# A change to a kernel

A Trainium2 kernel in raw Bass. Each change is traced through the code before it is run; then its result is given, and at the end why.

## The inputs

From the reference program:

~~~python
kernel_name = 'mk_gnn_resnorm_d2_gnn_r8_f4b518'
~~~

The reference program's inputs, by name, type and shape:

~~~text
x: float32 [6250, 160]
src: int32 [100000]
dst: int32 [100000]
edge_attr_10: float32 [100000, 10]
edge_attr_32: float32 [100000, 32]
edge_attr_4: float32 [100000, 4]
node_vec1: float32 [6250, 1]
L0_gnn_W1: float32 [64, 8, 64]
L0_gnn_W2: float32 [32, 8, 64]
L0_gnn_W3: float32 [64, 8, 32]
L0_gnn_W4: float32 [32, 8, 32]
L0_gnn_Wm: float32 [160, 160]
L0_gnn_bm: float32 [160]
L0_gnn_Wu: float32 [320, 160]
L0_gnn_bu: float32 [160]
L1_gnn_W_si0: float32 [64, 64]
L1_gnn_W_si1: float32 [32, 32]
L1_gnn_W_l1_0: float32 [64, 64]
L1_gnn_W_l1_1: float32 [32, 32]
L1_gnn_W_l2_00: float32 [64, 64]
L1_gnn_W_l2_10: float32 [32, 64]
L1_gnn_W_l2_01: float32 [64, 32]
L1_gnn_W_l2_11: float32 [32, 32]
L1_gnn_W_fc1: float32 [10, 100]
L1_gnn_W_fc2: float32 [100, 192]
~~~

## The kernel

This version passes the check below. Parts that the changes do not touch are left out, as marked.

~~~python
import math
from contextlib import ExitStack
import concourse.bass as bass
from concourse import mybir
F32 = mybir.dt.float32
I32 = mybir.dt.int32
BF16 = mybir.dt.bfloat16
ALU = mybir.AluOpType
ACT = mybir.ActivationFunctionType
AX = mybir.AxisListType
P = 128
NODES, EDGES = 6250, 100000
BLOCKS = 50
NODE_ROWS = BLOCKS * P
TILES = 784
PAD_NODE = NODES
CHUNK = 16
CHUNKS = TILES // CHUNK
BATCH = 4
BATCHES = TILES // BATCH
# ... lines 21 to 33 stand in the diff
S, V, D = 64, 32, 160
ROWS = 18
SLOTS = ROWS * P
LEAST = 14 * P
NB = 32
GW = NB * D
MW = D + 1
RW = D + 2
UW = 384
COPIES = 4
EPS = 1e-5
# ... lines 45 to 51 left out
    def step(self, ins):
        self.n += 1
        return ins.then_inc(self.sem, 1)
    def settle(self):
        self.eng.wait_ge(self.sem, self.base + self.n)
    def link(self, ins):
        self.step(ins)
        self.settle()
def unrolled(eng, tiles, unroll, *stages, at_body=None):
    most = max(lead for lead, _ in stages)
    for step in range(-most, 0):
        for lead, fn in stages:
            if step + lead >= 0:
                fn((step + lead) // unroll, (step + lead) % unroll)
    for step in range(tiles):
        if at_body and step % unroll == 0:
            at_body(step // unroll)
        for lead, fn in stages:
            if step + lead < tiles:
                fn((step + lead) // unroll, (step + lead) % unroll)
# ... lines 72 to 74 left out
    for step in range(-most, 0):
# ... lines 76 to 82 left out
    for step in range(loops * unroll, tiles):
# ... lines 84 to 94 left out
def build_program(nc, t, out):
    ctx = ExitStack()
    with ctx:
        def sb(name, shape, dt=F32, where=ctx):
            return where.enter_context(nc.sbuf_tensor(name, shape, dt))
# ... lines 100 to 103 left out
        def dram(name, shape):
            return nc.dram_tensor(name, shape, F32).ap()
        v = Shared()
        v.sb, v.ps, v.sem = sb, ps, sem
        v.products = dram("products", (NODE_ROWS, GW))
        v.sums0 = [dram(f"sums0_{r}", (TABLE_ROWS, MW)) for r in range(COPIES)]
# ... lines 110 to 115 stand in the diff
        v.batch_word = nc.dram_tensor("batch_word", (1, BATCHES + 1), I32).ap()
        v.near_rows = nc.dram_tensor("near_rows", (1, TILES * P), BF16).ap()
        v.ident = sb("ident", [P, P])
# ... lines 119 to 132 left out
        v.w_node1 = sb("w_node1", [V, 64])
        v.w_out0 = sb("w_out0", [96, S])
        v.w_out1 = sb("w_out1", [96, V])
# ... lines 136 to 142 stand in the diff
        v.before = sb("before", [P, P])
        v.earlier = sb("earlier", [P, CHUNK, CHUNK])
        v.held = [sb(f"held{k}", [P, FAST_BLOCKS]) for k in range(2)]
# ... lines 146 to 149 left out
        v.quarter_node = sb("quarter_node", [P, WINDOW])
        v.words = sb("words", [1, BATCHES + 1], I32)
# ... lines 152 to 158 stand in the diff
        setup_phase(nc, t, v)
# ... lines 160 to 165 stand in the diff
    with ExitStack() as local:
        sb = lambda name, shape, dt=F32: v.sb(name, shape, dt, local)
# ... lines 168 to 184 left out
        cleared = v.sem("setup_cleared", local)
# ... lines 186 to 190 left out
        with nc.Block() as block:
            @block.sync
            def _(sp):
                def load(dst, src):
                    n_loads[0] += 1
                    sp.dma_start(dst, src).then_inc(loaded, 16)
# ... lines 197 to 214 left out
                load(v.src_int[:], t["src_cols"])
                load(v.dst_int[:], t["dst_cols"])
                load(v.a_col[:], t["a_cols"])
                sp.dma_start(lengths[:], t["e10_t"].rearrange("r e -> (r e)").rearrange("(p q) -> p q", p=P)).then_inc(lengths_in, 16)
                sp.wait_ge(zeroed, 2)
                for j in range(3):
# ... lines 221 to 232 stand in the diff
                for n in range(3):
                    sp.wait_ge(split, 2 * n + 1)
                    sp.dma_start(v.length_parts[10 * n:10 * n + 10, :].rearrange("r e -> (r e)").rearrange("(p q) -> p q", p=P), parts[n][:]).then_inc(parts_out, 16)
                sp.wait_ge(cleared, 16)
                sp.wait_ge(parts_out, 48)
            @block.gpsimd
            def _(pool):
                pool.memset(v.ident[:], 0.0).then_inc(filled, 1)
# ... lines 241 to 306 left out
            def _(pe):
                pe.wait_ge(loaded, 16 * n_loads[0])
                for m, (m0, m1) in enumerate(((0, P), (P, MW))):
                    pe.matmul(psum[0:m1 - m0, m, 0:D], v.wm_t[:, 0, m0:m1], v.wu_bot[:, 0, :], start=True, stop=False)
                    last = pe.matmul(psum[0:m1 - m0, m, 0:D], v.wm_t[0:32, 1, m0:m1], v.wu_bot[0:32, 1, :],
                                     start=False, stop=True)
                last.then_inc(merged, 1)
def products_phase(nc, t, v):
    with ExitStack() as local:
# ... lines 316 to 337 left out
        with nc.Block() as block:
# ... lines 339 to 353 left out
            def _(sp):
                sp.wait_ge(blank, 2)
                sp.sem_inc(g_free, 2)
                def load(i, k):
                    b = i * 2 + k
                    sp.wait_ge(banks_full, b * 2 + 2)
                    sp.dma_start(xs[k][:], t["x_t"][0:S, bass.ds(b * P, P)]).then_inc(x_in[k], 16)
                    sp.dma_start(xv[k][:], t["x_t"][S:D, bass.ds(b * P, P)]).then_inc(x_in[k], 16)
# ... lines 362 to 410 left out
            def _(dve):
                dve.sem_inc(dve_done, 2)
                dve.sem_inc(rank_chain, 8)
                with dve.Fori(0, BLOCKS // 2) as i:
                    for k in range(2):
# ... lines 416 to 439 left out
                        at = bass.ds(b * CHUNK, CHUNK)
                        chain.step(dve.scalar_tensor_tensor(v.slot[:, at], v.bucket[:, at], float(SLOTS), place[:], ALU.mult, ALU.add))
def windows_phase(nc, t, v):
    with ExitStack() as local:
# ... lines 444 to 489 left out
        with nc.Block() as block:
# ... lines 491 to 519 left out
            def _(dve):
# ... lines 521 to 530 left out
                nodes = grid[:].rearrange("c j e -> c (j e)")
# ... lines 532 to 558 left out
                dve.tensor_tensor(near[:], grid[:], ints[:, 1, :].unsqueeze(2).broadcast_to([CHUNKS, CHUNK, P]), ALU.subtract).then_inc(near_ready, 1)
# ... lines 560 to 564 left out
                chain.link(dve.tensor_tensor(fall[:, 0:1], nodes[:, CHUNK * P - 1:], next_first[:], ALU.is_gt))
                chain.link(dve.tensor_reduce(fall[:, 1:2], falls[:, 0:CHUNK * P - 1], AX.X, ALU.max))
                chain.step(dve.tensor_tensor(fall[:, 2:3], fall[:, 0:1], fall[:, 1:2], ALU.add))
                dve.wait_ge(nodes_in, 64)
                for n in range(4):
                    chain.step(dve.tensor_scalar(junk[:, n, 0:P], edge_nodes[:, n, :], bound[:, n:n + 1], None, ALU.is_lt, ALU.add, accum_out=inside[:, n:n + 1]))
# ... lines 571 to 576 stand in the diff
                dve.wait_ge(held_summed, 1)
                chain.step(dve.tensor_scalar(misfit[:, 0:1], violations[0:FAST_BLOCKS, 16:17], float(SLOTS), 0.0, ALU.subtract, ALU.max))
                chain.link(dve.tensor_scalar(misfit[:, 1:2], violations[0:FAST_BLOCKS, 16:17], -1.0, float(LEAST), ALU.mult, ALU.add))
                chain.link(dve.tensor_scalar(misfit[:, 2:3], misfit[:, 1:2], 0.0, None, ALU.max))
                dve.tensor_tensor(misfit[:, 3:4], misfit[:, 0:1], misfit[:, 2:3], ALU.add).then_inc(misfit_ready, 1)
# ... lines 582 to 586 left out
            def _(pe):
                pe.wait_ge(counted, 1)
                pe.matmul(violations[0:FAST_BLOCKS, 16:17], v.held[BLOCKS % 2][:], v.ones[:, 0:1], start=True, stop=True).then_inc(held_summed, 1)
# ... lines 590 to 592 left out
                pe.matmul(violations[0:1, 0:1], misfit[:, 3:4], v.ones[0:FAST_BLOCKS, 0:1], start=False, stop=True).then_inc(violations_summed, 1)
# ... lines 594 to 606 left out
def layer0(nc, t, v):
    with ExitStack() as local:
        U = COPIES
        N = 4
# ... lines 611 to 616 left out
        rows = [big[:, NB * k:NB * k + NB, :] for k in range(2)]
# ... lines 618 to 663 left out
        zeroed, cleared = chunk_in
# ... lines 665 to 669 left out
        stores = [v.sem(f"n_stores{k}", local) for k in range(N)]
# ... lines 671 to 678 left out
        sums_turned = v.sem("n_sums_turned", local)
# ... lines 680 to 688 left out
        with nc.Block() as block:
            def nodes_sync(sp, fast):
                sp.sem_inc(stored, N)
                def load_rows(i, k):
                    b = i * N + k
                    if fast:
                        sp.wait_ge(agg_full, b + 1)
                        sp.dma_start(placed_rows[k], v.placed[bass.ds(b * SLOTS, SLOTS), :].rearrange("(p j) d -> p j d", p=P)).then_inc(blocks_in[k], 16)
                    else:
                        sp.wait_ge(sums_full, b + 1)
                        for r in range(COPIES):
                            sp.dma_start(tables[k][:, r, :], v.sums0[r][bass.ds(b * P, P), :]).then_inc(blocks_in[k], 16)
                def load(i, k):
                    at = bass.ds((i * N + k) * P, P)
                    sp.wait_ge(raw_chain, (i * N + k) * 3 + 1)
                    sp.dma_start(x[k][:], t["x"][at, :]).then_inc(loads[k], 16)
                    sp.dma_start(xs[k][:], t["x_t"][0:S, at]).then_inc(loads[k], 16)
# ... lines 706 to 714 stand in the diff
                def load_batch(i, h):
                    sp.wait_ge(built, i * 4 + h + 1)
                    edges = bass.ds(i * (CHUNK * P) + h * (4 * P), 4 * P)
# ... lines 718 to 725 left out
                sp.sem_inc(agg_full, N)
                nodes_sync(sp, True)
            def slow_sync(sp):
                sp.wait_ge(zeroed, 1)
                for r in range(COPIES):
                    for h in range(3):
                        sp.dma_start(v.sums0[r].rearrange("(p a) d -> p (a d)", p=P)[:, h * 17 * MW:(h + 1) * 17 * MW], flat[:, 0:17 * MW]).then_inc(cleared, 16)
# ... lines 733 to 780 left out
            def nodes_vector(dve, fast):
# ... lines 782 to 785 left out
                def select(i, k):
# ... lines 787 to 789 left out
                    for g in range(3):
                        part = slice(6 * g, 6 * g + 6)
                        last = dve.tensor_tensor(hot[k % 2][:, part, :], v.count_row[:].unsqueeze(1).broadcast_to([P, 6, P]),
# ... lines 793 to 803 left out
                def norm(i, k):
# ... lines 805 to 808 left out
                    mean, scale = stats[k][:, 6:7], stats[k][:, 10:11]
# ... lines 810 to 814 left out
                def finish(i, k):
# ... lines 816 to 823 left out
                    own = v.own[:, bass.ds(b, 1), :].rearrange("p a d -> p (a d)")
# ... lines 825 to 831 left out
            def fast_vector(dve):
                dve.memset(message[:, :, D:MW], 1.0).then_inc(ones_set, 1)
                dve.sem_inc(built, 4)
                def build(i, h):
# ... lines 836 to 843 left out
                    for j in range(WINDOW):
                        last = dve.scalar_tensor_tensor(spread[h % 2][:, j, :], p_node[h % 2][:], v.quarter_node[:, j:j + 1],
# ... lines 846 to 875 left out
            def nodes_tensor(pe, fast):
# ... lines 877 to 908 left out
                def turn_xn(i, k):
# ... lines 910 to 914 left out
                    for c in range(3):
                        last = pe.transpose(p_xn[k % 2][0:V, 1 + c, :], xn_parts[k][:, S + 32 * c:S + 32 * c + 32], v.ident[:])
                    last.then_inc(xn_full, 1)
                def outputs(i, k):
# ... lines 919 to 922 left out
                    for c in range(3):
                        last = pe.matmul(p_out[k % 2][:, 128 + 64 * c:192 + 64 * c], xn_v[k][:, c, :], v.w_node1[:], start=True, stop=True)
# ... lines 925 to 929 left out
            def fast_tensor(pe):
# ... lines 931 to 942 left out
                def expand(i, k):
# ... lines 944 to 951 left out
                    for j in range(WINDOW):
                        last = pe.matmul(p_msg[q][:, 0:D], spread[h % 2][:, j, q * P:q * P + P], windows[:, bass.ds(slot + j, 1), :].rearrange("p a b -> p (a b)"),
# ... lines 954 to 1013 left out
            def slow_scalar(act):
                with act.Fori(0, TILES // U) as i:
                    for k in range(U):
# ... lines 1017 to 1019 left out
                        act.copy(total[:, k, :], summed[k][:, 0:MW]).then_inc(totals, 1)
# ... lines 1021 to 1024 left out
def layer1_edges(nc, t, v):
    with ExitStack() as local:
# ... lines 1027 to 1034 left out
        hidden = v.sb("hidden", [100, U, P], F32, local)
        R = 10
# ... lines 1037 to 1053 stand in the diff
        msg = v.sb("e_msg", [P, U, 4, 96], F32, local)
        total = v.sb("e_total", [P, U, UW], F32, local)
# ... lines 1056 to 1059 left out
        p_bhid, p_trans, p_rad, p_acc, p_res = bank[0], bank[1], bank[2:6], bank[6:8], bank[1]
        y_in = [v.sem(f"y_in{k}", local) for k in range(Y_RING)]
        hid_full = v.sem("hid_full", local)
        hid_done = v.sem("hid_done", local)
        rad_full = v.sem("rad_full", local)
        columns = v.sem("columns", local)
        weighed = v.sem("weighed", local)
        sums_taken = v.sem("sums_taken", local)
        sums_turned = v.sem("sums_turned", local)
        turned_taken = v.sem("turned_taken", local)
        combined = v.sem("combined", local)
        added = v.sem("added", local)
# ... lines 1072 to 1074 left out
        rec_in, lengths_in = edges_in + [v.sem(f"e_rec_in{k}", local) for k in range(U, REC_RING)], scattered
# ... lines 1076 to 1082 left out
        prep_chain = columns
        hidden_psum = sums_taken
        hidden_ready = sums_turned
        sums_ready = turned_taken
        totals = combined
        scatter_done = added
# ... lines 1089 to 1094 stand in the diff
        ALL = SMALL_BLOCKS * TPB
        def block_end(fn):
            def at(i, k):
# ... lines 1098 to 1106 stand in the diff
            def fast_sync(sp):
                sp.sem_inc(hid_full, 4)
                sp.sem_inc(weighed, BODY)
                def load_block(i, q):
                    b = i * SUBS + q
                    first = sp.value_load(v.block_start[b:b + 1, :], min_val=0, max_val=TILES * P)
                    edges = bass.ds(first, BLOCK_EDGES)
# ... lines 1114 to 1120 stand in the diff
                    for h in range(TABLE_ROWS // P // 3):
                        sp.dma_start(v.sums1[r].rearrange("(p a) d -> p (a d)", p=P)[:, h * 3 * UW:(h + 1) * 3 * UW],
                                     msg[:, 0:3, :, :].rearrange("p a g c -> p (a g c)")).then_inc(cleared, 16)
                with sp.Fori(0, TILES // U) as i:
                    for k in range(U):
                        tile = i * U + k
                        sp.wait_ge(sums_ready, tile + 1)
                        sp.dma_start(attr[:, k, :], t["e4_cols"][:, bass.ds(tile, 1), :].rearrange("p a b -> p (a b)")).then_inc(edges_in[k], 16)
                        sp.dma_start(lengths[:, k, :], t["e10_t"][:, bass.ds(tile * P, P)]).then_inc(edges_in[k], 16)
                        sp.dma_start(targets[:, k, :], t["dst_rows"][bass.ds(tile, 1), :].broadcast_to([P, P])).then_inc(edges_in[k], 16)
# ... lines 1131 to 1142 left out
            def slow_gpsimd(pool):
# ... lines 1144 to 1151 left out
                def scatter(i, k):
                    pool.wait_ge(totals, i * U + k + 1)
                    pool.sem_inc(passed, 1)
                    pool.indirect_dma_start(v.sums1[k][:, :], bass.IndirectOffsetOnAxis(target_idx[k][:, 0:1], 0),
                                            total[:, k, :], None, compute_op=ALU.add).then_inc(scattered[k], 16)
# ... lines 1157 to 1163 left out
            def fast_vector(dve):
                for q in range(LENGTHS_RING):
                    dve.memset(b_lengths[q][:], 0.0).then_inc(padded, 1)
# ... lines 1167 to 1180 stand in the diff
                def tile_after(i, q):
# ... lines 1182 to 1212 stand in the diff
            def slow_vector(dve):
                dve.memset(msg[:], 0.0).then_inc(zeroed, 1)
                dve.wait_ge(cleared, CLEARS)
                dve.sem_inc(parts_dve, 2)
                def prepare(i, k):
# ... lines 1218 to 1223 left out
                    dve.tensor_copy(source_idx[k][:], v.src_int[:, bass.ds(tile, 1)]).then_inc(idx_ready, 1)
# ... lines 1225 to 1248 left out
            def fast_tensor(pe):
                pe.sem_inc(added, BODY)
                pe.sem_inc(rad_full, 2 * TPB)
                pe.sem_inc(sums_turned, 2)
                pe.sem_inc(combined, 1)
                def hide(i, k):
# ... lines 1255 to 1257 left out
                    b = i * SUBS + q
                    if c == 0:
                        pe.wait_ge(lengths_in[b % LENGTHS_RING], 48 * (b // LENGTHS_RING) + 48)
                    pe.wait_ge(hid_done, b * 2 + c + 1)
# ... lines 1262 to 1299 stand in the diff
                def hide(i, k):
                    pe.wait_ge(edges_in[k], i * 48 + 48)
                    pe.wait_ge(hidden_ready, i * U + k + 1)
                    pe.matmul(p_hid[k % 2][0:100, 0:P], v.fc1[:], lengths[:, k, :], start=True, stop=True).then_inc(hidden_psum, 1)
                def radial(i, k):
# ... lines 1305 to 1307 left out
                    pe.matmul(p_w[k % 2][:, 0:192], hidden[:, k, :], v.fc2[:], start=True, stop=True).then_inc(rad_full, 1)
# ... lines 1309 to 1318 left out
            def fast_scalar(act):
                act.sem_inc(hid_done, 1)
                act.sem_inc(sums_taken, 2)
                act.sem_inc(turned_taken, 1)
                act.wait_ge(padded, LENGTHS_RING)
                def load_lengths(b):
                    first = act.value_load(v.block_start[b:b + 1, :], min_val=0, max_val=TILES * P)
                    for n in range(3):
                        act.dma_start(b_lengths[b % LENGTHS_RING][32 * n:32 * n + 30, :], v.length_parts[:, bass.ds(first, BLOCK_EDGES)]).then_inc(lengths_in[b % LENGTHS_RING], 16)
                for b in range(LENGTHS_RING):
                    load_lengths(b)
                def rectify(i, k):
                    q, c = k // TPB, k % TPB
                    if c > 1:
                        return
                    b = i * SUBS + q
# ... lines 1335 to 1352 stand in the diff
                def rectify(i, k):
                    tile = i * U + k
                    act.wait_ge(hidden_psum, tile + 1)
                    act.wait_ge(sums_ready, tile + 1)
                    act.activation(hidden[:, k, :], p_hid[k % 2][0:100, 0:P], ACT.Relu).then_inc(hidden_ready, 1)
                def weigh(i, k):
# ... lines 1359 to 1361 left out
                    for c in range(3):
                        last = act.activation(msg[:, k, 1 + c, 0:S], prod[:, k, 1, :], ACT.Copy, scale=attr[:, k, 1 + c:2 + c])
                    last.then_inc(parts_act, 1)
                def copy_totals(i, k):
# ... lines 1366 to 1368 left out
                    act.copy(total[:, k, :], p_sum[k][:, 0:UW]).then_inc(totals, 1)
# ... lines 1370 to 1373 left out
def layer1_nodes(nc, t, v, out):
    with ExitStack() as local:
        sb = lambda name, shape: [v.sb(f"{name}{k}", shape, F32, local) for k in range(2)]
        sums, sums_t = sb("f_sums", [P, COPIES, UW]), sb("f_sums_t", [96, 512])
# ... lines 1378 to 1380 left out
        spread_ready = v.sem("f_spread_ready", local)
        root_ready = v.sem("f_root_ready", local)
        part_ready = v.sem("f_part_ready", local)
        fast_stores = v.sem("f_fast_stores", local)
        passed = v.sem("f_passed", local)
        loads = [v.sem(f"f_loads{k}", local) for k in range(2)]
        stores = [fast_stores, v.sem("f_stores1", local)]
        stored, pe_steps, act_steps = spread_ready, root_ready, part_ready
        dve_chain = v.sem("f_dve_chain", local)
        var_ready = v.sem("f_var_ready", local)
        res_ready = v.sem("f_res_ready", local)
# ... lines 1392 to 1399 stand in the diff
                    body(i, (0, 1))
                body(FULL // 2, (0,))
# ... lines 1402 to 1409 stand in the diff
                def body(i, ks):
                    for k in ks:
                        at = bass.ds((i * 2 + k) * P, P)
                        sp.wait_ge(stored, i * 2 + k + 1)
                        for r in range(COPIES):
                            sp.dma_start(sums[k][:, r, :], v.sums1[r][at, :]).then_inc(loads[k], 16)
                    for k in ks:
                        sp.wait_ge(res_ready, i * 2 + k + 1)
                        rows = P if len(ks) == 2 else NODES - FULL * P
                        sp.dma_start(out[bass.ds((i * 2 + k) * P, rows), :], res[k][0:rows, :]).then_inc(stores[k], 16)
                        sp.wait_ge(stores[k], i * 16 + 16)
# ... lines 1421 to 1427 left out
            def slow_tensor(pe):
                def body(i, ks):
                    for k in ks:
                        b = i * 2 + k
                        pe.wait_ge(loads[k], i * 16 * LOADS + 16 * LOADS)
                        for g in range(4):
                            for r in range(COPIES):
                                last = pe.matmul(p_t[k][0:96, P * g:P * g + P], sums[k][:, r, 96 * g:96 * g + 96], v.ident[:],
# ... lines 1436 to 1439 left out
                        for c in range(3):
                            last = pe.matmul(p_o[k][:, S + 32 * c:S + 32 * c + 32], sums_t[k][:, P * (c + 1):P * (c + 2)], v.w_out1[:],
# ... lines 1442 to 1447 left out
            def fast_scalar(act):
                act.wait_ge(spread_ready, 1)
                act.activation(deviation[:], variance[:], ACT.Sqrt).then_inc(root_ready, 1)
            def slow_scalar(act):
                def body(i, ks):
                    for k in ks:
                        b = i * 2 + k
                        act.wait_ge(pe_steps, b * 2 + 1)
                        act.copy(sums_t[k][:], p_t[k][0:96, :]).then_inc(act_steps, 1)
                        act.wait_ge(var_ready, b + 1)
                        act.activation(stats[k][:, 9:10], stats[k][:, 8:9], ACT.Sqrt).then_inc(act_steps, 1)
                blocks(act, body)
            @block.scalar
# ... lines 1461 to 1473 stand in the diff
                    for k in ks:
                        b = i * 2 + k
                        a = v.a_col[:, bass.ds(b, 1)]
                        chain = Chain(dve, dve_chain, b * STEPS)
                        dve.wait_ge(pe_steps, b * 2 + 2)
                        own = v.own[:, bass.ds(b, 1), :].rearrange("p a d -> p (a d)")
# ... lines 1480 to 1491 left out
def kernel(**inputs):
# ... lines 1493 to 1496 left out
    def padded(w, rows, fill=0):
        p = np.full((rows,) + w.shape[1:], fill, w.dtype)
        p[:w.shape[0]] = w
        return p
# ... lines 1501 to 1509 left out
    arrays = {
# ... lines 1511 to 1513 left out
        "src_cols": src.reshape(TILES, P).T, "dst_cols": dst.reshape(TILES, P).T,
        "dst_flat": padded(a["dst"], EB, PAD_NODE).reshape(EB, 1),
        "e32_t": e32.T,
        "e32_cols": e32.reshape(TILES, P, NB).transpose(1, 0, 2),
        "e4_cols": padded(a["edge_attr_4"], EP).reshape(TILES, P, 4).transpose(1, 0, 2),
        "e10_t": padded(a["edge_attr_10"], EB).T,
# ... lines 1520 to 1525 stand in the diff
        "w_node0": np.concatenate([a["L1_gnn_W_l1_0"], a["L1_gnn_W_si0"]], axis=1),
        "w_node1": np.concatenate([a["L1_gnn_W_l1_1"], a["L1_gnn_W_si1"]], axis=1),
        "w_out0": np.concatenate([a["L1_gnn_W_l2_00"], a["L1_gnn_W_l2_10"]]),
        "w_out1": np.concatenate([a["L1_gnn_W_l2_01"], a["L1_gnn_W_l2_11"]]),
        "fc1": a["L1_gnn_W_fc1"], "fc2": a["L1_gnn_W_fc2"],
# ... lines 1531 to 1537 left out
~~~

## The check

Each version is built for the chip and then run in the instruction-level simulator with its race detector on. The run must end, and the outputs must be finite and agree with the reference within bounds. A version can fail by a data race, a semaphore race, a deadlock, NaN or inf, wrong values, a read of memory that it has not written, or a refusal by the build. The simulator fills memory that was never written with NaN and refuses most reads of bytes that still belong to an earlier tile. The race detector takes semaphore waits and drains, with what follows from them, as order. Queue order serves between TensorE's matmuls and transposes, except in the row-tile case below; on another engine it does not order a compute instruction's write after an earlier compute instruction's read, whatever the distance. It also counts as data races, when nothing orders them, two engines on one PSUM bank and 32-partition quadrant, reads included; two matmuls from different row tiles of one tiling mode into one bank and quadrant; and two Pool instructions in which different Q7 cores both read or both write the same 16 partitions, the cores being counted from each operand's start partition. A wait on an engine's compute instruction covers its earlier compute instructions. Most reads of SBUF or PSUM bytes last written under another tensor's name are refused, padding included.

## Change 1, to the kernel above

~~~diff
--- before.py
+++ after.py
@@ -21,13 +21,15 @@
 WINDOW = 4
 SPAN = 40
 FAST_BLOCKS = -(-NODES // P)
-TPB = 5
+TPB = 6
 BLOCK_EDGES = TPB * P
 HALF = BLOCK_EDGES // 2
-SUB = 32
-SUBS = P // SUB
+SUB = 42
+SUBS = 3
+GROUP = SUBS * SUB
+GROUPS = -(-NODES // GROUP)
 TAIL = CHUNK * P
-SMALL_BLOCKS = SUBS * FAST_BLOCKS
+SMALL_BLOCKS = -(-NODES // SUB)
 MSG = 320
 TABLE_ROWS = NODE_ROWS + P
 DUMP = NODE_ROWS
@@ -110,6 +112,7 @@
         v.placed = dram("placed", (FAST_BLOCKS * SLOTS, RW))
         v.sums1 = [dram(f"sums1_{r}", (TABLE_ROWS, UW)) for r in range(COPIES)]
         v.y_table = dram("y_table", (FAST_BLOCKS * P, D))
+        v.own_table = dram("own_table", (FAST_BLOCKS * P, D))
         v.block_start = nc.dram_tensor("block_start", (2 * P, 1), I32).ap()
         v.length_parts = nc.dram_tensor("length_parts", (30, TILES * P + TAIL), BF16).ap()
         v.chunk_group = nc.dram_tensor("chunk_group", (CHUNKS + 1, 1), I32).ap()
@@ -136,7 +139,7 @@
         v.fc1 = sb("fc1", [10, 100])
         v.fc2 = sb("fc2", [100, 192])
         v.fc1_parts = sb("fc1_parts", [96, 100], BF16)
-        v.w_post = sb("w_post", [P, 384])
+        v.w_post = sb("w_post", [P, 480])
         v.slot = sb("slot", [P, BLOCKS * CHUNK], I32)
         v.local = sb("local", [P, TILES])
         v.bucket = sb("bucket", [P, BLOCKS * CHUNK])
@@ -152,7 +155,6 @@
         v.scattered_order = sb("scattered_order", [1, 1], I32)
         v.unblocked_order = sb("unblocked_order", [1, 1], I32)
         v.own = sb("own", [P, BLOCKS, D])
-        v.moments = sb("moments", [P, BLOCKS, 2])
         v.count_row = sb("count_row", [P, P])
         v.block_base = sb("block_base", [P, SMALL_BLOCKS])
         v.a_col = sb("a_col", [P, BLOCKS])
@@ -160,6 +162,9 @@
         products_phase(nc, t, v)
         windows_phase(nc, t, v)
         layer0(nc, t, v)
+        v.grouped = sb("grouped", [GROUP, GROUPS, D])
+        v.grouped_moments = sb("grouped_moments", [GROUP, GROUPS, 2])
+        v.grouped_a = sb("grouped_a", [GROUP, GROUPS])
         layer1_edges(nc, t, v)
         layer1_nodes(nc, t, v, out)
 def setup_phase(nc, t, v):
@@ -221,12 +226,15 @@
                     for i in range(3):
                         load(fc1_all[32 * j + 10 * i:32 * j + 10 * i + 10, :], t["fc1"])
                 load(v.w_post[0:S, 0:64], t["w_out0"][0:S, :])
-                load(v.w_post[S:P, 64:96], t["w_out1"][0:S, :])
-                for i in range(3):
-                    load(v.w_post[32 * i:32 * i + 32, 96 + 32 * i:128 + 32 * i], t["w_out1"][S:96, :])
-                load(v.w_post[96:128, 192:256], t["w_out0"][S:96, :])
-                load(v.w_post[0:32, 256:320], t["w_out0"][S:96, :])
-                load(v.w_post[32:64, 320:384], t["w_out0"][S:96, :])
+                load(v.w_post[64:96, 64:96], t["w_out1"][S:96, :])
+                load(v.w_post[96:128, 96:128], t["w_out1"][S:96, :])
+                load(v.w_post[0:S, 192:224], t["w_out1"][0:S, :])
+                load(v.w_post[64:96, 128:192], t["w_out0"][S:96, :])
+                load(v.w_post[0:S, 320:352], t["w_out1"][0:S, :])
+                load(v.w_post[96:128, 224:288], t["w_out0"][S:96, :])
+                load(v.w_post[0:S, 352:384], t["w_out1"][0:S, :])
+                load(v.w_post[0:32, 384:416], t["w_out1"][S:96, :])
+                load(v.w_post[0:32, 416:480], t["w_out0"][S:96, :])
                 sp.wait_ge(zeroed, 3)
                 sp.dma_start(v.placed.rearrange("(a s) d -> a s d", s=SLOTS)[:, LEAST:, :].rearrange("a (p r) d -> p a (r d)", p=P),
                              zeros[:].unsqueeze(1).broadcast_to([P, FAST_BLOCKS, TAIL_ROWS * RW // P])).then_inc(cleared, 16)
@@ -571,6 +579,7 @@
                 chain.step(dve.tensor_scalar(full_tiles[:], full_tiles[:], float(TILES - 1), float(P), ALU.min, ALU.mult))
                 chain.settle()
                 chain.link(dve.tensor_tensor(starts[:], full_tiles[:], inside[:], ALU.add))
+                chain.link(dve.tensor_scalar(starts[:], starts[:], float(EDGES), None, ALU.min))
                 dve.tensor_copy(start_int[:], starts[:, 0:2]).then_inc(start_ready, 1)
                 chain.link(dve.tensor_tensor(excess[:], starts[:, 2:4], starts[:, 0:2], ALU.subtract))
                 dve.tensor_scalar(excess[:], excess[:], float(BLOCK_EDGES), 0.0, ALU.subtract, ALU.max).then_inc(excess_ready, 1)
@@ -706,9 +715,11 @@
                     sp.dma_start(xv[k][0:96, :], t["x_t"][S:D, at]).then_inc(loads[k], 16)
                 def store(i, k):
                     sp.wait_ge(outs_ready, i * N + k + 3)
-                    sp.dma_start(v.y_table[bass.ds((i * N + k) * P, P), :], y[k][:]).then_inc(stores[k], 16)
+                    at = bass.ds((i * N + k) * P, P)
+                    sp.dma_start(v.y_table[at, :], y[k][:]).then_inc(stores[k], 16)
+                    sp.dma_start(v.own_table[at, :], v.own[:, bass.ds(i * N + k, 1), :].rearrange("p a d -> p (a d)")).then_inc(stores[k], 16)
                 def landed(i, k):
-                    sp.wait_ge(stores[k], i * 16 + 16)
+                    sp.wait_ge(stores[k], i * 32 + 32)
                     sp.sem_inc(stored, 1)
                 (unrolled if fast else skewed)(sp, FAST_BLOCKS, N, (7 if fast else 4, load_rows), (5 if fast else 4, load), (1, store), (0, landed))
             def fast_sync(sp):
@@ -1037,17 +1048,20 @@
         Y_RING = 16
         LENGTHS_RING = 4
         REC_RING = 8
+        COLUMNS = 4
         b_rec = [v.sb(f"b_rec{q}", [P, TPB, 6], I32, local) for q in range(REC_RING)]
-        b_column = [v.sb(f"b_column{q}", [P, TPB], F32, local) for q in range(4)]
+        b_column = [v.sb(f"b_column{q}", [P, TPB], F32, local) for q in range(COLUMNS)]
         b_lengths = [v.sb(f"b_lengths{q}", [96, BLOCK_EDGES], BF16, local) for q in range(LENGTHS_RING)]
         b_hidden = [v.sb(f"b_hidden{q}", [100, TPB, P], F32, local) for q in range(2)]
         f_y = v.sb("f_y", [P, Y_RING, D], F32, local)
         f_hot = v.sb("f_hot", [P, R, 4, SUB], F32, local)
-        f_msg = v.sb("f_msg", [P, R, MSG], F32, local)
-        block_sums = [v.sb(f"block_sums{q}", [P, MSG], F32, local) for q in range(2)]
-        sums_t = v.sb("sums_t", [P, 3, 4, SUBS, SUB], F32, local)
-        block_whole = v.sb("block_whole", [P, D], F32, local)
-        block_stats = v.sb("block_stats", [P, 8], F32, local)
+        f_msg = v.sb("f_msg", [P, R, 2, D], F32, local)
+        level_sums = [v.sb(f"level_sums{q}", [SUB, D], F32, local) for q in range(2)]
+        turned_sums = [v.sb(f"turned_sums{q}", [3 * SUB, D], F32, local) for q in range(2)]
+        sums_t = v.sb("sums_t", [P, 4, GROUP], F32, local)
+        last_t = v.sb("last_t", [V, 4, GROUP], F32, local)
+        block_whole = v.sb("block_whole", [GROUP, D], F32, local)
+        block_stats = v.sb("block_stats", [GROUP, 8], F32, local)
         prod = v.sb("prod", [P, U, 2, S], F32, local)
         w2e = v.sb("w2e", [P, U, V], F32, local)
         dot = v.sb("dot", [P, U, 3, V], F32, local)
@@ -1089,6 +1103,7 @@
         zeroed = v.sem("e_zeroed", local)
         cleared = v.sem("e_cleared", local)
         padded = zeroed
+        own_in = cleared
         CLEARS = 16 * COPIES * (TABLE_ROWS // P // 3)
         STEPS = 5
         BODY = SUBS * TPB
@@ -1098,9 +1113,11 @@
                 if k % TPB == TPB - 1:
                     fn(i, k // TPB, i * SUBS + k // TPB)
             return at
+        def blocks_done(i):
+            return min(i * SUBS + SUBS, SMALL_BLOCKS)
         def group_end(fn):
             def at(i, k):
-                if k == BODY - 1:
+                if i * BODY + k == blocks_done(i) * TPB - 1:
                     fn(i)
             return at
         with nc.Block() as block:
@@ -1114,7 +1131,15 @@
                     if b >= REC_RING:
                         sp.wait_ge(weighed, (b - REC_RING) * TPB + TPB + BODY)
                     sp.dma_start(b_rec[b % REC_RING][:].rearrange("p j a -> p (j a)"), t["records"][edges, :].rearrange("(p j) a -> p (j a)", p=P)).then_inc(rec_in[b % REC_RING], 16)
-                unrolled(sp, SMALL_BLOCKS, SUBS, (0, load_block))
+                for b in range(REC_RING):
+                    load_block(b // SUBS, b % SUBS)
+                last = NODES - (GROUPS - 1) * GROUP
+                sp.dma_start(v.grouped[:, 0:GROUPS - 1, :], v.own_table[0:(GROUPS - 1) * GROUP, :].rearrange("(g p) d -> p g d", p=GROUP)).then_inc(own_in, 16)
+                sp.dma_start(v.grouped[0:last, GROUPS - 1, :], v.own_table[(GROUPS - 1) * GROUP:NODES, :]).then_inc(own_in, 16)
+                sp.dma_start(v.grouped[last:GROUP, GROUPS - 1, :], v.own_table[0:GROUP - last, :]).then_inc(own_in, 16)
+                sp.dma_start(v.grouped_a[:], t["a_groups"]).then_inc(own_in, 16)
+                for b in range(REC_RING, SMALL_BLOCKS):
+                    load_block(b // SUBS, b % SUBS)
             def slow_sync(sp):
                 sp.wait_ge(zeroed, 1)
                 for r in range(COPIES):
@@ -1167,14 +1192,15 @@
                 def localise(i, q):
                     b = i * SUBS + q
                     dve.wait_ge(rec_in[b % REC_RING], 16 * (b // REC_RING) + 16)
-                    dve.tensor_scalar(b_column[q][:], b_rec[b % REC_RING][:, :, 1], v.block_base[:, bass.ds(b, 1)], None, ALU.subtract).then_inc(columns, 1)
+                    dve.tensor_scalar(b_column[b % COLUMNS][:], b_rec[b % REC_RING][:, :, 1], v.block_base[:, bass.ds(b, 1)], None, ALU.subtract).then_inc(columns, 1)
                 def select(i, k):
-                    q, j, r, tile = k // TPB, k % TPB, k % R, i * BODY + k
+                    q, j, tile = k // TPB, k % TPB, i * BODY + k
+                    b, r = i * SUBS + q, tile % R
                     if j == 0:
-                        dve.wait_ge(columns, i * SUBS + q + 1)
+                        dve.wait_ge(columns, b + 1)
                     dve.wait_ge(added, tile + BODY - R + 1)
-                    dve.scalar_tensor_tensor(f_hot[:, r, :, :], v.count_row[:, 0:SUB].unsqueeze(1).broadcast_to([P, 4, SUB]), b_column[q][:, j:j + 1],
-                                             b_rec[(i * SUBS + q) % REC_RING][:, j, 2:6].bitcast(F32).unsqueeze(2).broadcast_to([P, 4, SUB]), ALU.is_equal, ALU.mult)
+                    dve.scalar_tensor_tensor(f_hot[:, r, :, :], v.count_row[:, 0:SUB].unsqueeze(1).broadcast_to([P, 4, SUB]), b_column[b % COLUMNS][:, j:j + 1],
+                                             b_rec[b % REC_RING][:, j, 2:6].bitcast(F32).unsqueeze(2).broadcast_to([P, 4, SUB]), ALU.is_equal, ALU.mult)
                     if j == 2:
                         if tile_after(i, q) is not None:
                             localise(*tile_after(i, q))
@@ -1182,31 +1208,33 @@
                     i, q = i + (q + 1) // SUBS, (q + 1) % SUBS
                     return None if isinstance(i, int) and i * SUBS + q >= SMALL_BLOCKS else (i, q)
                 def weigh(i, k):
-                    r, tile = k % R, i * BODY + k
-                    w = p_rad[k % 4]
+                    tile = i * BODY + k
+                    r, w = tile % R, p_rad[tile % 4]
                     dve.wait_ge(y_in[tile % Y_RING], 16 * (tile // Y_RING) + 16)
                     dve.wait_ge(rad_full, tile + 2 * TPB + 1)
-                    dve.tensor_tensor(f_msg[:, r, 0:128].rearrange("p (g c) -> p g c", g=2), w[:, 0:128].rearrange("p (g c) -> p g c", g=2),
+                    dve.tensor_tensor(f_msg[:, r, :, 0:S], w[:, 0:128].rearrange("p (g c) -> p g c", g=2),
                                       f_y[:, tile % Y_RING, 0:S].unsqueeze(1).broadcast_to([P, 2, S]), ALU.mult)
-                    dve.tensor_tensor(f_msg[:, r, 128:320].rearrange("p (g i c) -> p g i c", g=2, i=3),
+                    dve.tensor_tensor(f_msg[:, r, :, S:D].rearrange("p g (i c) -> p g i c", i=3),
                                       w[:, 128:192].rearrange("p (g c) -> p g c", g=2).unsqueeze(2).broadcast_to([P, 2, 3, V]),
                                       f_y[:, tile % Y_RING, S:D].rearrange("p (i c) -> p i c", i=3).unsqueeze(1).broadcast_to([P, 2, 3, V]), ALU.mult).then_inc(weighed, 1)
                 def finish(i):
                     chain = Chain(dve, end_dve, i * 6 + 6)
-                    a = v.a_col[:, bass.ds(i, 1)]
-                    own = v.own[:, bass.ds(i, 1), :].rearrange("p a d -> p (a d)")
+                    a = v.grouped_a[:, i:i + 1]
+                    own = v.grouped[:, i, :]
                     vectors = own[:, S:D].rearrange("p (c i) -> p i c", i=3)
+                    if i == 0:
+                        dve.wait_ge(own_in, 64)
                     dve.wait_ge(combined, i + 2)
                     whole = block_whole[:, S:D].rearrange("p (c i) -> p i c", i=3)
-                    chain.step(dve.scalar_tensor_tensor(block_whole[:, 0:S], p_res[:, 0:S], a, own[:, 0:S], ALU.mult, ALU.add))
-                    chain.link(dve.scalar_tensor_tensor(whole, p_res[:, S:D].rearrange("p (i c) -> p i c", i=3), a, vectors, ALU.mult, ALU.add))
+                    chain.step(dve.scalar_tensor_tensor(block_whole[:, 0:S], p_res[0:GROUP, 0:S], a, own[:, 0:S], ALU.mult, ALU.add))
+                    chain.link(dve.scalar_tensor_tensor(whole, p_res[0:GROUP, S:D].rearrange("p (i c) -> p i c", i=3), a, vectors, ALU.mult, ALU.add))
                     dve.sem_inc(passed_dve, 1)
                     chain.step(dve.tensor_copy(own, block_whole[:]))
                     chain.link(dve.bn_stats(block_stats[:, 0:6], block_whole[:]))
                     dve.sem_inc(passed_dve, 1)
                     chain.link(dve.bn_aggr(block_stats[:, 6:8], block_stats[:, 0:6]))
                     dve.sem_inc(passed_dve, 1)
-                    chain.step(dve.tensor_copy(v.moments[:, bass.ds(i, 1), :].rearrange("p a d -> p (a d)"), block_stats[:, 6:8]))
+                    chain.step(dve.tensor_copy(v.grouped_moments[:, i, :], block_stats[:, 6:8]))
                 dve.sem_inc(end_dve, 6)
                 localise(0, 0)
                 unrolled(dve, ALL, BODY, (9, select), (8, weigh), (0, group_end(finish)))
@@ -1262,38 +1290,45 @@
                     pe.matmul(p_bhid[0:100, 0:HALF], v.fc1_parts[:], b_lengths[b % LENGTHS_RING][:, c * HALF:(c + 1) * HALF], start=True, stop=True).then_inc(hid_full, 1)
                 def radial(i, k):
                     q, j, tile = k // TPB, k % TPB, i * BODY + k
+                    b = i * SUBS + q
                     if j == 0:
-                        pe.wait_ge(hid_done, (i * SUBS + q) * 2 + 3)
+                        pe.wait_ge(hid_done, b * 2 + 3)
                     pe.wait_ge(weighed, tile + BODY - 3)
-                    pe.matmul(p_rad[k % 4][:, 0:192], b_hidden[q % 2][:, j, :], v.fc2[:], start=True, stop=True).then_inc(rad_full, 1)
+                    pe.matmul(p_rad[tile % 4][:, 0:192], b_hidden[b % 2][:, j, :], v.fc2[:], start=True, stop=True).then_inc(rad_full, 1)
                 def add_up(i, k):
-                    q, j, r, tile = k // TPB, k % TPB, k % R, i * BODY + k
+                    q, j, tile = k // TPB, k % TPB, i * BODY + k
+                    b, r = i * SUBS + q, tile % R
                     if j == 0:
-                        pe.wait_ge(sums_taken, i * SUBS + q + 1)
+                        pe.wait_ge(sums_taken, b + 1)
                     pe.wait_ge(weighed, tile + BODY + 1)
-                    pe.matmul(p_acc[q % 2][:, 0:MSG], f_hot[:, r, :, :].rearrange("p s n -> p (s n)"), f_msg[:, r, :],
-                              start=(j == 0), stop=(j == TPB - 1)).then_inc(added, 1)
+                    turned = lambda: pe.matmul(p_acc[b % 2][0:3 * SUB, D:MSG], f_hot[:, r, 1:4, :].rearrange("p s n -> p (s n)"), f_msg[:, r, 1, :],
+                                               start=(j == 0), stop=(j == TPB - 1))
+                    level = lambda: pe.matmul(p_acc[b % 2][0:SUB, 0:D], f_hot[:, r, 0, :], f_msg[:, r, 0, :], start=False, stop=False)
+                    if j == 0:
+                        turned()
+                        level().then_inc(added, 1)
+                    else:
+                        level()
+                        turned().then_inc(added, 1)
                 def turn(i, q, b):
                     pe.wait_ge(sums_taken, b + 3)
                     pe.wait_ge(turned_taken, b + 1)
                     if q == 0:
                         pe.wait_ge(end_dve, i * 6 + 2)
                     pe.sem_inc(passed_pe, 1)
-                    pe.transpose(p_trans[:, 0:128], block_sums[q % 2][:, 0:128], v.ident[:])
-                    pe.transpose(p_trans[:, 128:256], block_sums[q % 2][:, 128:256], v.ident[:])
-                    pe.transpose(p_trans[0:64, 256:384], block_sums[q % 2][:, 256:320], v.ident[:]).then_inc(sums_turned, 1)
+                    pe.transpose(p_trans[:, 0:SUB], level_sums[b % 2][:, 0:128], v.ident[0:SUB, 0:SUB])
+                    pe.transpose(p_trans[:, SUB:4 * SUB], turned_sums[b % 2][:, 0:128], v.ident[0:3 * SUB, 0:3 * SUB])
+                    pe.transpose(p_trans[0:V, 4 * SUB:5 * SUB], level_sums[b % 2][:, 128:D], v.ident[0:SUB, 0:SUB])
+                    pe.transpose(p_trans[0:V, 5 * SUB:8 * SUB], turned_sums[b % 2][:, 128:D], v.ident[0:3 * SUB, 0:3 * SUB]).then_inc(sums_turned, 1)
                 def combine(i):
-                    pe.wait_ge(turned_taken, i * SUBS + SUBS + 1)
+                    pe.wait_ge(turned_taken, blocks_done(i) + 1)
                     pe.wait_ge(end_dve, i * 6 + 2)
-                    def scaled_by(n, s, rows=P):
-                        return sums_t[0:rows, n, s, :, :].rearrange("p b n -> p (b n)")
-                    pe.matmul(p_res[:, 0:S], scaled_by(0, 0), v.w_post[:, 0:64], start=True, stop=False)
-                    pe.matmul(p_res[:, S:D], scaled_by(1, 0), v.w_post[:, 96:192], start=False, stop=False)
-                    for c in range(3):
-                        pe.matmul(p_res[:, S + 32 * c:S + 32 * c + 32], scaled_by(0, 1 + c), v.w_post[:, 64:96], start=False, stop=False)
-                    pe.matmul(p_res[:, 0:S], scaled_by(1, 1), v.w_post[:, 192:256], start=False, stop=False)
-                    pe.matmul(p_res[:, 0:S], scaled_by(2, 2, 64), v.w_post[0:64, 256:320], start=False, stop=False)
-                    pe.matmul(p_res[:, 0:S], scaled_by(2, 3, 64), v.w_post[0:64, 320:384], start=False, stop=True).then_inc(combined, 1)
+                    pe.matmul(p_res[0:GROUP, 0:128], sums_t[:, 0, :], v.w_post[:, 0:128], start=True, stop=False)
+                    pe.matmul(p_res[0:GROUP, 0:96], sums_t[:, 1, :], v.w_post[:, 128:224], start=False, stop=False)
+                    pe.matmul(p_res[0:GROUP, 0:128], sums_t[:, 2, :], v.w_post[:, 224:352], start=False, stop=False)
+                    pe.matmul(p_res[0:GROUP, 128:D], sums_t[0:S, 3, :], v.w_post[0:S, 352:384], start=False, stop=False)
+                    pe.matmul(p_res[0:GROUP, 128:D], last_t[:, 0, :], v.w_post[0:V, 384:416], start=False, stop=False)
+                    pe.matmul(p_res[0:GROUP, 0:S], last_t[:, 3, :], v.w_post[0:V, 416:480], start=False, stop=True).then_inc(combined, 1)
                 unrolled(pe, ALL, BODY, (14, hide), (9, radial), (6, add_up), (4, block_end(turn)), (1, group_end(combine)))
             def slow_tensor(pe):
                 pe.sem_inc(sums_ready, U)
@@ -1335,18 +1370,20 @@
                     if c == 0:
                         act.wait_ge(rad_full, b * TPB + TPB)
                     act.wait_ge(hid_full, b * 2 + c + 5)
-                    act.activation(b_hidden[q % 2][:, :, 64 * c:64 * c + 64], p_bhid[0:100, 0:HALF].rearrange("h (p j) -> h j p", j=TPB), ACT.Relu).then_inc(hid_done, 1)
+                    act.activation(b_hidden[b % 2][:, :, 64 * c:64 * c + 64], p_bhid[0:100, 0:HALF].rearrange("h (p j) -> h j p", j=TPB), ACT.Relu).then_inc(hid_done, 1)
                     if c == 1 and b + LENGTHS_RING < SMALL_BLOCKS:
                         load_lengths(b + LENGTHS_RING)
                 def take_sums(i, q, b):
                     act.wait_ge(added, b * TPB + TPB + BODY)
                     act.wait_ge(sums_turned, b + 1)
-                    act.copy(block_sums[q % 2][:], p_acc[q % 2][:, 0:MSG]).then_inc(sums_taken, 1)
+                    act.copy(turned_sums[b % 2][:], p_acc[b % 2][0:3 * SUB, D:MSG])
+                    act.copy(level_sums[b % 2][:], p_acc[b % 2][0:SUB, 0:D]).then_inc(sums_taken, 1)
                 def take_turned(i, q, b):
                     act.wait_ge(sums_turned, b + 3)
                     act.wait_ge(combined, i + 1)
-                    act.copy(sums_t[:, 0:2, :, q, :], p_trans[:, 0:256].rearrange("p (a s n) -> p a s n", a=2, s=4))
-                    act.copy(sums_t[0:64, 2, :, q, :], p_trans[0:64, 256:384].rearrange("p (s n) -> p s n", s=4)).then_inc(turned_taken, 1)
+                    nodes = slice(SUB * q, SUB * q + SUB)
+                    act.copy(sums_t[:, :, nodes], p_trans[:, 0:4 * SUB].rearrange("p (s n) -> p s n", s=4))
+                    act.copy(last_t[:, :, nodes], p_trans[0:V, 4 * SUB:8 * SUB].rearrange("p (s n) -> p s n", s=4)).then_inc(turned_taken, 1)
                 unrolled(act, ALL, BODY, (14, rectify), (5, block_end(take_sums)), (3, block_end(take_turned)))
             def slow_scalar(act):
                 act.sem_inc(hidden_ready, 2)
@@ -1392,8 +1429,9 @@
         STEPS = 6
         LOADS = COPIES
         FULL = NODES // P
-        PARTS = [(b, min(b + 12, FULL)) for b in range(0, FULL, 12)]
-        variance, deviation, scale = [v.sb(f"f_{name}", [P, FAST_BLOCKS], F32, local) for name in ("variance", "deviation", "scale")]
+        WHOLE = NODES // GROUP
+        PARTS = [(g, min(g + 12, WHOLE)) for g in range(0, WHOLE, 12)]
+        variance, deviation, scale = [v.sb(f"f_{name}", [GROUP, GROUPS], F32, local) for name in ("variance", "deviation", "scale")]
         with nc.Block() as block:
             def blocks(eng, body):
                 with eng.Fori(0, FULL // 2) as i:
@@ -1402,8 +1440,8 @@
             def fast_sync(sp):
                 for part, (b0, b1) in enumerate(PARTS):
                     sp.wait_ge(part_ready, part + 1)
-                    sp.dma_start(out[b0 * P:b1 * P, :].rearrange("(b p) d -> p b d", p=P), v.own[:, b0:b1, :]).then_inc(fast_stores, 16)
-                sp.dma_start(out[FULL * P:, :], v.own[0:NODES - FULL * P, FULL, :]).then_inc(fast_stores, 16)
+                    sp.dma_start(out[b0 * GROUP:b1 * GROUP, :].rearrange("(b p) d -> p b d", p=GROUP), v.grouped[:, b0:b1, :]).then_inc(fast_stores, 16)
+                sp.dma_start(out[WHOLE * GROUP:, :], v.grouped[0:NODES - WHOLE * GROUP, WHOLE, :]).then_inc(fast_stores, 16)
                 sp.wait_ge(fast_stores, 16 * len(PARTS) + 16)
             def slow_sync(sp):
                 sp.sem_inc(stored, 2)
@@ -1461,13 +1499,13 @@
             def _(act):
                 choose(act, v.unblocked_order, fast_scalar, slow_scalar)
             def fast_vector(dve):
-                dve.tensor_scalar_add(variance[:], v.moments[:, 0:FAST_BLOCKS, 1], EPS).then_inc(spread_ready, 1)
+                dve.tensor_scalar_add(variance[:], v.grouped_moments[:, :, 1], EPS).then_inc(spread_ready, 1)
                 dve.wait_ge(root_ready, 1)
                 dve.reciprocal(scale[:], deviation[:]).then_inc(passed, 1)
                 dve.wait_ge(passed, 1)
                 for part, (b0, b1) in enumerate(PARTS):
                     for b in range(b0, b1 + (part == len(PARTS) - 1)):
-                        last = dve.tensor_scalar(v.own[:, b, :], v.own[:, b, :], v.moments[:, b, 0:1], scale[:, b:b + 1], ALU.subtract, ALU.mult)
+                        last = dve.tensor_scalar(v.grouped[:, b, :], v.grouped[:, b, :], v.grouped_moments[:, b, 0:1], scale[:, b:b + 1], ALU.subtract, ALU.mult)
                     last.then_inc(part_ready, 1)
             def slow_vector(dve):
                 def body(i, ks):
@@ -1520,6 +1558,7 @@
         "records": np.concatenate([padded(a["src"], EB, PAD_NODE).reshape(EB, 1), padded(a["dst"], EB, PAD_NODE).reshape(EB, 1),
                                    padded(a["edge_attr_4"], EB).view(np.int32)], axis=1),
         "a_cols": padded(a["node_vec1"], NODE_ROWS).reshape(BLOCKS, P).T,
+        "a_groups": padded(a["node_vec1"], GROUPS * GROUP).reshape(GROUPS, GROUP).T,
         "w1": w1.reshape(S, 512), "w2": w2.reshape(V, 512), "w3": w3.reshape(S, 256), "w4": w4.reshape(V, 256),
         "wm_t": np.concatenate([parts_first(a["L0_gnn_Wm"]), a["L0_gnn_bm"].reshape(1, D)]).T,
         "wu_top": parts_first(a["L0_gnn_Wu"][:D]), "wu_bot": a["L0_gnn_Wu"][D:], "bu": a["L0_gnn_bu"].reshape(1, D),
~~~

### Trace

1. Hunks in order.
- Constants: TPB 6, BLOCK_EDGES 768, HALF 384, SUB 42, SUBS 3, GROUP 126, GROUPS 50, SMALL_BLOCKS 149; hence BODY 18, ALL 894.
- New DRAM `own_table`, 6272 rows. `w_post` grows to 480 columns. `moments` is removed. `grouped`, `grouped_moments` and `grouped_a` are added after layer0.
- Nine loads into `w_post`.
- `starts` clamped to EDGES.
- layer0 `store`: a second DMA on `stores[k]`, and the wait goes to 32 per trip.
- New shapes for `f_msg`, `sums_t` and the block tiles; new `level_sums`, `turned_sums`, `last_t`. `own_in = cleared`.
- `blocks_done`, `group_end`.
- SP: four DMAs on `own_in`.
- DVE, PE, ACT: ring indices by `tile` or `b`; two matmuls per `add_up` in banks 6 and 7; four transposes and six matmuls in bank 1.
- layer1_nodes works by groups. The host adds `a_groups`.

2. `own_table`. `store` waits `outs_ready` at `i * N + k + 3` and then reads `y[k]` and `v.own` block b. The DVE lines that write `own` and increment `outs_ready` are left out. Two DMAs give 32 per trip, and `landed` waits `i * 32 + 32`, the full count. All 49 blocks are stored, rows 0 to 6271, and the reads stop at row 6249.

3. `grouped`. The first DMA fills groups 0 to 48 from rows 0 to 6173. `last` = 6250 − 6174 = 76, so partitions 0:76 of group 49 get real rows and 76:126 get rows 0:50. `a_groups` is 6300 padded values as [126, 50]. Four DMAs make 64, and `finish(0)` has `dve.wait_ge(own_in, 64)`. In the printed lines `cleared` is otherwise incremented only in `slow_sync`, the other branch. The growth is 32,000 + 400 + 200 bytes per partition; the total cannot be formed.

4. Clamp. Block 148 covers nodes 6216 to 6257, which includes pad node 6250. The clamp keeps the 352 pad edges out of `excess`. Pad edges that are loaded carry zero attributes from `padded`. First edge plus 768 stays inside TAIL = 2048. The lines computing `bound` and `block_base` from SUB are left out.

5. Rings under BODY 18. `k % R`, `k % 4` and `q % 2` would break across groups; every printed one is now `tile % R`, `tile % 4` or `b % 2`.
- `select(t)` waits `added` at t + 9; less the 18 preset, `add_up(t − 10)` is done. That frees slot r of `f_hot`, and of `f_msg` for the later `weigh(t)`.
- `radial(t)` waits `weighed` at t + 15, so `weigh(t − 4)` has left the bank.
- `rectify(b, 0)` waits `rad_full` 6b + 6; less 12, that is 6(b − 1) radials, so block b − 2 is finished with `b_hidden[b % 2]`.
- `load_block(b)` waits for the weigh of the last tile of block b − 8.

6. Does `localise(b + 1)` overwrite `b_column` under an unfinished read on DVE? The slot last served block b − 3, whose last select is tile 6b − 13. `select(6b + 2)` waited for `add_up(6b − 8)`, which waited for `weigh(6b − 8)`, issued after that select. The chain of waits closes it.

7. `add_up` accumulation. At j = 0 `turned` has `start=True` on 126 partitions. The Trainium skill, "PSUM — Partial Sum Buffer", states that a first matmul clears the written-bits of the whole bank on each quadrant it writes, here all four, and that a later matmul overwrites where bits are clear. So `level` with `start=False` overwrites columns 0:160 at j = 0 and adds at j = 1 to 5. The columns 0:160 and 160:320 are disjoint, as that idiom needs. Both contract over 128 rows from partition 0. `added` rides on the second matmul; "TensorE: Matmul & The Clock Gate" in the Trainium skill states that matmuls end in program order. `sums_taken` at b + 1, preset 2, frees the bank after block b − 2; the increment on the second copy covers the first.

8. Bank 1. The transposes fill columns 0:42, 42:168, 168:210 and 210:336, under 512, and all operands start at partition 0. `turn(b)` waits `turned_taken` b + 1, the ACT read of block b − 1. At q = 0 it waits `end_dve` 6i + 2, the second `p_res` read of `finish(i − 1)`, whose base is 6i. `combine(i)` waits `blocks_done(i) + 1`: 4 for i = 0, 150 for i = 49, and the count reaches 1 + 149. `take_turned` waits `combined` i + 1 before rewriting `sums_t`. No two engines meet in the bank.

9. Last group. It has blocks 147 and 148 only; `group_end` fires at tile 893 = 49·18 + 11. Columns 84:126 of `sums_t` and `last_t` keep group 48's data, written under the same names and finite. Only rows 0:76 reach `out`.

10. Values in `combine`. Rows of `sums_t` are 0:64 scalars, 64:96 component 0, 96:128 component 1; `last_t` holds component 2.
- Slot 0: `w_out0[0:S]` to output 0:64, `w_out1[S:96]` to 64:96 and 96:128; `last_t[:, 0]` supplies 128:160.
- Slot 1: columns 128:192 take component 0 to 0:64; 192:224 take scalars to 64:96.
- Slot 2: columns 224:288 take component 1 to 0:64; 320:352 take scalars to 96:128.
- Slot 3: scalars to 128:160; `last_t[:, 3]` to 0:64.
These are the old terms: g = 0 with s = 0, g = 1 with s = 1 to 3. Columns 128:160 have their bits cleared by the first matmul, so the fourth overwrites the transpose data. The off-blocks of `w_post` must be zero; the zeroing line is left out.

11. Deadlock, by step number within each queue.
- PE: `combine(i)` at 18i + 16 needs `take_turned(3i + 2)`, ACT step 18i + 14, which needs `turn` at PE step 18i + 13.
- DVE: `finish(i)` at 18i + 17 follows `weigh(18i + 25)`, whose radial is at PE step 18i + 16.
- PE: `turn(i + 1, 0)` at 18i + 19 waits for that finish, which needs nothing later.
- `hide(b, 1)` at 6b − 13 needs `rectify(b, 0)` at ACT 6b − 14, which needs the radial at PE 6b − 16; ACT's earlier `take_turned(b − 3)` needs PE 6b − 17.
- `add_up(b, 0)` at 6b − 6 needs `take_sums(b − 2)` at ACT 6b − 12.
Each of these waits points backwards. The fast Pool lines are left out.

12. layer1_nodes. WHOLE = 49, so PARTS has five entries ending (48, 49); the last also normalises group 49. The tail store follows the wait `part_ready` 5, and the final wait is 96 for six DMAs. `grouped_moments` is written for all 50 groups in `finish`.

13. Weighing. The printed lines show no race, no cycle, no unwritten read and no lost term. What remains open lies in unseen lines: the `own` write against `outs_ready`, `bound` and `block_base`, the zeroing of `w_post`, the fast Pool lines, and SBUF space. The riskiest new access is `level` with `start=False` into a reused bank, closed by `start=(j == 0)` on `turned`, issued first over all four quadrants. The forecast is a pass.

Verdict before the run: it passes the check (chance of passing: 68 in 100).

### Result

The version passed the check. It also gave the right result on a Trainium2 chip.

## Why change 1 passed

A near version read memory that it had not written, or went out of bounds:

~~~text
RuntimeError: Attempt to read data for sbuf tensor grouped (id: 171) accessed memory that's potentially conflicting with
  - big (line 101, 
~~~

From that version to this one:

~~~diff
--- before.py
+++ after.py
@@ -1137,4 +1137,5 @@
                 sp.dma_start(v.grouped[:, 0:GROUPS - 1, :], v.own_table[0:(GROUPS - 1) * GROUP, :].rearrange("(g p) d -> p g d", p=GROUP)).then_inc(own_in, 16)
                 sp.dma_start(v.grouped[0:last, GROUPS - 1, :], v.own_table[(GROUPS - 1) * GROUP:NODES, :]).then_inc(own_in, 16)
+                sp.dma_start(v.grouped[last:GROUP, GROUPS - 1, :], v.own_table[0:GROUP - last, :]).then_inc(own_in, 16)
                 sp.dma_start(v.grouped_a[:], t["a_groups"]).then_inc(own_in, 16)
                 for b in range(REC_RING, SMALL_BLOCKS):
@@ -1223,5 +1224,5 @@
                     vectors = own[:, S:D].rearrange("p (c i) -> p i c", i=3)
                     if i == 0:
-                        dve.wait_ge(own_in, 48)
+                        dve.wait_ge(own_in, 64)
                     dve.wait_ge(combined, i + 2)
                     whole = block_whole[:, S:D].rearrange("p (c i) -> p i c", i=3)
~~~

The tightest place is the last group of `grouped`. The tile is allocated after layer0, and the message shows that its bytes had belonged to layer0's `big`. With GROUP = 126 the last group has `last` = 6250 − 49·126 = 76 real rows, yet `finish(i)` takes `own = v.grouped[:, i, :]` on all 126 partitions.

The rule is the check's own: most reads of SBUF or PSUM bytes last written under another tensor's name are refused, padding included. The near version had no DMA into `v.grouped[last:GROUP, GROUPS - 1, :]`, so partitions 76 to 125 of group 49 had not been written as `grouped` when `finish(49)` first read them; its `tensor_copy` into `own` comes only after that read. The message names `grouped` and `big` but not the reader; it is likely the first `scalar_tensor_tensor` of `finish(49)`.

The passing version fills those 50 partitions from `v.own_table[0:GROUP - last, :]`. Four DMAs on `own_in` give 64, and `dve.wait_ge(own_in, 64)` waits for the full count; the Trainium skill, "DMA: Bandwidth & Descriptors", states that only the full increment means the data has landed. The filler never reaches `out`, since the tail store reads `v.grouped[0:NODES - WHOLE * GROUP, WHOLE, :]`, 76 rows. The near version on a chip: not run.

The trace in hindsight. The forecast was right. Step 3 decided it: "76:126 get rows 0:50", with four DMAs matched to the wait at 64. That is the line the near version lacked, though step 13 ranked the `start=False` matmul as riskiest instead. Steps 2, 4, 10 and 11 rested on left-out lines: the writer of `own` against `outs_ready`, `bound` and `block_base`, the zeroing of `w_post`, the fast Pool lines. Step 4's claim that the clamp keeps pad edges out of `excess` was an inference from unseen code. The pass settles SBUF space, the `own` ordering as the race detector sees it, and the values for these inputs.

To carry over. When a change regroups rows into a newly allocated tile whose last group is partial, check that every partition which compute reads there, padding included, is first written under the new name, and that the wait counts the filler DMA too.
